# A change to a kernel

A Trainium2 kernel in raw Bass for eight cores. Each change is traced through the code before it is run; then its result is given, and at the end why.

## The inputs

From the reference program:

~~~python
kernel_name = 'mk_adj_resnorm_d2_adj_r2_43e054'
_drawn_inputs = setup_inputs
def setup_inputs(seed: int=0):
    np.random.seed(seed)
    _w = jnp.asarray
    def _rec_inputs():
        import jax
        import jax.numpy as jnp
        _gk = jax.random.key(seed)
        x = -9.806e-05 + 1 * jax.random.normal(jax.random.fold_in(_gk, 1), (4096, 64), jnp.float32)
        _w = (1.0 + jnp.arange(4096, dtype=jnp.float32)) ** (-0.5)
        _w = _w / _w.mean()
        _pij = jnp.clip(0.00195312 * _w[:, None] * _w[None, :], 0.0, 1.0)
        _a = jax.random.uniform(jax.random.fold_in(_gk, 2), (4096, 4096)) < _pij
        adj = _a.astype(jnp.int32)
        return (x, adj)
    x, adj = _rec_inputs()
    def _L0_gnn_setup():
        import jax, jax.numpy as jnp
        import numpy as np
        ALPHA = 0.2
        NEG_BIG = -9000000000000000.0
        key = jax.random.key(seed)
        k1, k2, k3, k4, k5 = jax.random.split(key, 5)
        N, M, F_in, F_out = (4096, 4096, 64, 64)
        item_embs = jax.random.normal(k1, (N, F_in), dtype=jnp.float32)
        entity_embs = jax.random.normal(k2, (M, F_in), dtype=jnp.float32)
        adj = jax.random.randint(k3, (N, M), 0, 2, dtype=jnp.int32)
        W = jax.random.normal(k4, (F_in, F_out), dtype=jnp.float32)
        a = jax.random.normal(k5, (2 * F_out, 1), dtype=jnp.float32)
        return {'item_embs': item_embs, 'entity_embs': entity_embs, 'adj': adj, 'W': W, 'a': a}
    _L0_gnn_all = _L0_gnn_setup()
    _L0_gnn_in = {k: v for k, v in _L0_gnn_all.items() if k in ('entity_embs', 'W', 'a')}
    del _L0_gnn_all
    def _L1_gnn_setup():
        import jax, jax.numpy as jnp
        import numpy as np
        N = 4096
        F_IN = 64
        F_OUT = 64
        ALPHA = 0.2
        NEG_INF = -9000000000000000.0
        key = jax.random.key(seed)
        k1, k2, k3, k4 = jax.random.split(key, 4)
        h = jax.random.normal(k1, (N, F_IN), dtype=jnp.float32)
        adj = jax.random.randint(k2, (N, N), 0, 2, dtype=jnp.int32)
        W = jax.random.normal(k3, (F_OUT, F_IN), dtype=jnp.float32) * (1.0 / np.sqrt(F_IN))
        a = jax.random.normal(k4, (2 * F_OUT,), dtype=jnp.float32) * (1.0 / np.sqrt(2 * F_OUT))
        return {'h': h, 'adj': adj, 'W': W, 'a': a}
    _L1_gnn_all = _L1_gnn_setup()
    _L1_gnn_in = {k: v for k, v in _L1_gnn_all.items() if k in ('W', 'a')}
    del _L1_gnn_all
    return {'x': x, 'adj': adj, 'L0_gnn_entity_embs': _L0_gnn_in['entity_embs'], 'L0_gnn_W': _L0_gnn_in['W'], 'L0_gnn_a': _L0_gnn_in['a'], 'L1_gnn_W': _L1_gnn_in['W'], 'L1_gnn_a': _L1_gnn_in['a']}
def setup_inputs(seed=0):
    import zlib
    import numpy as np
    out = dict(_drawn_inputs(seed))
    spreads = {}
    factors = {}
    for name, (base, spread) in spreads.items():
        noise = np.random.default_rng([zlib.crc32(name.encode()), seed]).standard_normal(out[name].shape)
        drawn = base * np.exp(spread * noise) if base else spread * noise
        out[name] = jnp.asarray(drawn.astype(out[name].dtype))
    for name, factor in factors.items():
        out[name] = (out[name] * factor).astype(out[name].dtype)
    return out
~~~

## The kernel

This version passes the check below. Parts that the changes do not touch are left out, as marked.

~~~python
from contextlib import ExitStack
import concourse.bass as bass
from concourse import mybir
ALU = mybir.AluOpType
ACT = mybir.ActivationFunctionType
AX = mybir.AxisListType
F32 = mybir.dt.float32
BF16 = mybir.dt.bfloat16
I32 = mybir.dt.int32
P = 128
CORES = 8
QUADS = 4
QUAD = P // QUADS
SLOPE = 0.2
EPS = 1e-5
LN2 = 0.6931471805599453
HEIGHT = 1300.0
LARGE = 3e38
BIG = 2.0 ** 60
UNIT = 1.0 / BIG
MASKED = 112.0
WINDOWS = 8
WINDOW = 160.0
TOP = 80.0
OWN_GROUP = 5
CHUNKS = 4
def two_attention_layers(nc, adj, entities, nodes, nodes_T, weights_of_layers, out):
    _, T, F = nodes.shape
    N = T * P
    B = out.shape[0]
    GT = B // P
    G = N // B
    CT = T // CHUNKS
    HALF = P // 2
    OWN = slice(OWN_GROUP * GT, (OWN_GROUP + 1) * GT)
    QUERIES, KEYS = 0, 1
    SLOTS = 3
    BANKS = 5
    PROBS = 20
    STEPS = (G + 1) * T
    FIRST, LAST = G, G + 1
    SPLIT = (OWN_GROUP + 1) * GT
    TILES = (range(T), range(SPLIT), range(SPLIT, T))
    TURN_AT, KEEP_ATTENDED_AT, KEEP_DEN_AT, TURN_DEN_AT = 4, 8, 8, 8
    LATE = (0, 1, G - 1)
    DEN_AT = 17
    GUARD_SUMS_AT, KEEP_SUMS_AT, TURN_GUARD_AT = 16, 20, 20
    GUARD_AT = (17, 24)
    S_AT, KEEP_S_AT = (16, 24), (20, 28)
    U_AT, KEEP_U_AT = (24, 28), (27, 31)
    SUM_AT = 4
    OWN_ROWS_AT, OWN_AT = 15, 16
    EXP_NEG_AT = 25
    WEIGHTS_AT = 15
    OTHERS_AT = (5, 7, 9, 11, 13, 15, 17, 19, 21)
    ATTENDED_ROWS_AT, ROWS_AT = T - 1, (5, 10)
    LAST_ACC_AT, LAST_DEN_AT = 2, 4
    LAST_ROWS_AT, LAST_AT = (3, 7), 9
    LAST_EXP_NEG_AT, LAST_SQUARES_AT, LAST_WEIGHTS_AT = 8, 10, 14
    LAST_SUMS_AT, LAST_KEEP_SUMS_AT, LAST_TURN_AT, LAST_GUARD_AT = 16, 20, 20, 21
    with ExitStack() as ctx:
        def sb(name, shape, dt):
            return ctx.enter_context(nc.sbuf_tensor(name, shape, dt))
        def bank(name, shape):
            return ctx.enter_context(nc.psum_tensor(name, shape, F32))
        def sem(name):
            return ctx.enter_context(nc.semaphore(name))
        edges = sb("edges", [P, SLOTS, T, B], BF16)
        values = [sb("values0", [P, T, F], F32), sb("values1", [P, T, F], F32)]
        x = sb("x", [P, T, F], F32)
        halves = sb("halves", [P, T // 2, F], F32)
        probs = sb("probs", [P, PROBS, B], F32)
        s_row = sb("s_row", [P, 2, B], F32)
        u_rows = sb("u_rows", [P, 2, B], BF16)
        u_wide = sb("u_wide", [P, GT, P], BF16)
        u_whole = sb("u_whole", [P, GT], F32)
        acc_sb = sb("acc_sb", [P, GT, P], F32)
        sums_sb = sb("sums_sb", [P, GT, P], F32)
        attended = sb("attended", [P, 2, GT, P], F32)
        tmp_a = sb("tmp_a", [P, GT, F], F32)
        tmp_b = sb("tmp_b", [P, GT, F], F32)
        nodes_T_sb = sb("nodes_T_sb", [P, B], F32)
        query_weights = sb("query_weights", [P, P], F32)
        diag = sb("diag", [P, B], F32)
        ident = sb("ident", [P, P], F32)
        ident_b = sb("ident_b", [P, P], BF16)
        ones_b = sb("ones_b", [P, P], BF16)
        shift = sb("shift", [P, 2], F32)
        ones = sb("ones", [P, P], F32)
        half = sb("half", [P, 1], F32)
        half_neg = sb("half_neg", [P, GT], F32)
        window_at = sb("window_at", [P, WINDOWS], F32)
        window_log = sb("window_log", [P, 3, WINDOWS], F32)
        w_sb = sb("w_sb", [P, 3 * F + 4], F32)
        w0T_sb, w1_sb = (w_sb[0:F, i * F:(i + 1) * F] for i in range(2))
        w1T_sb = w_sb[:, 2 * F:3 * F]
        a_sb = w_sb[0:F, 3 * F:].rearrange("f (l c) -> f l c", l=2)
        a_rep = sb("a_rep", [F, 2, 2, P], F32)
        w_all = sb("w_all", [P, 2, 2, F], F32)
        w_squares = sb("w_squares", [P, F], F32)
        value_sum = sb("value_sum", [P, 2, F], F32)
        sum_T = sb("sum_T", [F, P], F32)
        d_col = sb("d_col", [P, 2, T], F32)
        nd8_col = sb("nd8_col", [P, 2, T], F32)
        s_col = sb("s_col", [P, T + GT], F32)
        s8_col = sb("s8_col", [P, GT], F32)
        s_over = sb("s_over", [P, T + GT], F32)
        s_rest = sb("s_rest", [P, T + GT], F32)
        ends = sb("ends", [P, 2], F32)
        end_max = sb("end_max", [2, 1], F32)
        end_diag = sb("end_diag", [2, 2], F32)
        span = sb("span", [P, 2, 7], F32)
        z_col = sb("z_col", [P, 2, T], F32)
        z_all = sb("z_all", [P, T, WINDOWS], F32)
        z_new = sb("z_new", [P, GT, WINDOWS], F32)
        guard_weights = sb("guard_weights", [P, 2, T, WINDOWS], BF16)
        den_ones = sb("den_ones", [P, WINDOWS + 1], F32)
        key_sum = sb("key_sum", [P, F], F32)
        found = sb("found", [P, GT, WINDOWS], F32)
        logs = sb("logs", [P, GT, WINDOWS], F32)
        heights = sb("heights", [P, 4, GT], F32)
        u_col = sb("u_col", [P, 2, GT], F32)
        raw_dens = sb("raw_dens", [P, 2, GT], F32)
        last_empty = sb("last_empty", [P, 2, GT], F32)
        last_dens = sb("last_dens", [P, 4, GT], F32)
        last_stats = sb("last_stats", [P, 6, GT], F32)
        pairs_ident = sb("pairs_ident", [P, F], F32)
        den_rows = sb("den_rows", [P, 1], F32)
        key_weight = sb("key_weight", [P, 1], F32)
        parts = sb("parts", [P, 4, GT], F32)
        dens = sb("dens", [P, 3, GT], F32)
        stats = sb("stats", [P, 4, GT], F32)
        score = [bank(f"score{i}", [P, B]) for i in range(BANKS)]
        acc = [bank(f"acc{i}", [P, B]) for i in range(2)]
        sums = bank("sums", [P, B])
        weights_in = sem("weights_in")
        values_in = sem("values_in")
        first_nodes_in = sem("first_nodes_in")
        nodes_in = sem("nodes_in")
        chunk_in = [[sem(f"chunk_in{s}_{c}") for c in range(CHUNKS)] for s in range(SLOTS)]
        nodes_T_in = [sem(f"nodes_T_in{i}") for i in range(2)]
        query_weights_done = sem("query_weights_done")
        query_weights_kept = sem("query_weights_kept")
        rows_spread = sem("rows_spread")
        rows_kept = sem("rows_kept")
        diag_made = sem("diag_made")
        shift0_made = sem("shift0_made")
        u_wide_made = sem("u_wide_made")
        consts_made = sem("consts_made")
        ones_made = sem("ones_made")
        reps_made = sem("reps_made")
        w_done = sem("w_done")
        w_kept = sem("w_kept")
        span1_made = sem("span1_made")
        cols0_made = sem("cols0_made")
        d1_made = sem("d1_made")
        ends_made = sem("ends_made")
        ends_turned = sem("ends_turned")
        end_diag_made = sem("end_diag_made")
        ends_spread = sem("ends_spread")
        ends_kept = sem("ends_kept")
        z0_made = sem("z0_made")
        z1_made = sem("z1_made")
        weights_made = sem("weights_made")
        values_added = sem("values_added")
        sum_T_done = sem("sum_T_done")
        sum_T_kept = sem("sum_T_kept")
        sum_done = sem("sum_done")
        sum_kept = sem("sum_kept")
        primed = sem("primed")
        guard_done = sem("guard_done")
        sums_kept = sem("sums_kept")
        sums_turned = sem("sums_turned")
        guard_read = sem("guard_read")
        scored = sem("scored")
        filled = sem("filled")
        exped = sem("exped")
        used = sem("used")
        counted = sem("counted")
        acc_kept = sem("acc_kept")
        turn_done = sem("turn_done")
        attended_made = sem("attended_made")
        rows_ready = sem("rows_ready")
        rows_summed = sem("rows_summed")
        key_sum_made = sem("key_sum_made")
        den_read = sem("den_read")
        empty_made = sem("empty_made")
        last_empty_made = sem("last_empty_made")
        turners_made = sem("turners_made")
        mean_made = sem("mean_made")
        squared = sem("squared")
        parts_made = sem("parts_made")
        parts_exped = sem("parts_exped")
        den_made = sem("den_made")
        neg_made = sem("neg_made")
        neg_exped = sem("neg_exped")
        spread_var_made = sem("spread_var_made")
        scale_made = sem("scale_made")
        rest_made = sem("rest_made")
        normed = sem("normed")
        stored = sem("stored")
        pool_step = sem("pool_step")
        dve_step = sem("dve_step")
        block = ctx.enter_context(nc.Block())
        def layer_of(n):
            return n // G
        def guard_of(k):
            n, jt = divmod(k, T)
            return n if n < G or jt < SPLIT else LAST
        def first_step(m):
            return m * T if m < LAST else G * T + SPLIT if m == LAST else STEPS
        def part_of(m):
            return max(0, m - G + 1)
        def queries_at(n):
            return slice(n * GT, (n + 1) * GT)
        def edge_slot(n):
            return (n if n < G else OWN_GROUP) % SLOTS
        def edges_come(n):
            return 16 * ((n if n < G else OWN_GROUP) // SLOTS + 1)
        def s_use(n):
            return 2 * n
        def u_use(m):
            return 2 * m + 1 if m < LAST else 2 * G + 2
        def u_cells():
            return u_wide[:, :, :].rearrange("p t (r c) -> p t r c", c=QUAD)
        def window_columns(per_tile, count):
            return per_tile.unsqueeze(2).to_broadcast([P, count, WINDOWS])
        def per_window(row, count):
            return row.unsqueeze(1).to_broadcast([P, count, WINDOWS])
        def wide(column):
            return column.unsqueeze(2).to_broadcast([P, GT, F])
        def over(row, count):
            return row.unsqueeze(1).to_broadcast([P, count, F])
        def guard_bank(m):
            return acc[m % 2] if m - 1 in LATE or m == LAST else sums
        def row_bank(m):
            return acc[1] if m == 0 else acc[m % 2]
        def guard_copy(m):
            return m if m < 2 else 3 if m == 2 else m + 1 if m < FIRST else 10 if m == FIRST else 12
        def den_copy(m):
            return 2 if m == 0 else m + 3 if m < G - 1 else (11, 13, 14)[m - G + 1]
        def sums_out(c):
            return score[0] if c == 14 else acc[(0, 1, 0, 0, 1, 0, 1, 0, 1, 0, 0, 1, 1, 0)[c]]
        def rows_of(g):
            return 3 * g + (g > OWN_GROUP)
        def due(pair, n):
            return pair[n in LATE]
        def turned(m):
            return acc[m % 2][:, B // 2:].rearrange("p (t f) -> p t f", t=GT)
        def turned_den(m):
            return acc[m % 2][:, P:P + GT] if m < LAST else score[0][:, 0:GT]
        def last_room(m):
            rows = attended[:, m % 2, :, :]
            return rows[:, :, 0:F], rows[:, :, F:]
        def by_tile(rows):
            return rows.rearrange("q (t p) -> q t p", t=GT)
        @block.sync
        def _(sp):
            def load_nodes_T(g):
                h = g % 2 * HALF
                sp.dma_start(nodes_T_sb[h:h + HALF, :], nodes_T[g]).then_inc(nodes_T_in[g % 2], 16)
            sp.dma_start(w_sb[:, :], weights_of_layers).then_inc(weights_in, 16)
            sp.dma_start(values[0][:, :, :], entities).then_inc(values_in, 16)
            load_nodes_T(0)
            sp.dma_start(x[:, 0:GT, :], nodes[:, 0:GT, :]).then_inc(first_nodes_in, 16)
            load_nodes_T(1)
            sp.wait_ge(chunk_in[0][CHUNKS - 2], 16)
            sp.dma_start(x[:, GT:T, :], nodes[:, GT:T, :]).then_inc(nodes_in, 16)
            for g in range(2, G):
                sp.wait_ge(rows_spread, s_use(g - 2) + 1)
                load_nodes_T(g)
            sp.wait_ge(normed, G + 1)
            sp.dma_start(out.rearrange("(p t) f -> p t f", t=GT),
                         values[0][:, OWN, :]).then_inc(stored, 16)
            sp.wait_ge(stored, 16)
        @block.gpsimd
        def _(pool):
            steps = [0]
            def mine(ins):
                steps[0] += 1
                ins.then_inc(pool_step, 1)
                pool.wait_ge(pool_step, steps[0])
            def load(g):
                if g >= SLOTS:
                    pool.wait_ge(guard_done, g - SLOTS + 1)
                    pool.wait_ge(scored, T * (g - SLOTS + 1))
                for c in range(CHUNKS):
                    pool.dma_start(edges[:, g % SLOTS, c * CT:(c + 1) * CT, :], adj[g, c]
                                   ).then_inc(chunk_in[g % SLOTS][c], 16)
            def add_values():
                rows, count = values[0], T // 2
                while count >= 1:
                    ins = pool.tensor_tensor(halves[:, 0:count, :], rows[:, 0:count, :],
                                             rows[:, count:2 * count, :], ALU.add)
                    if count == 1:
                        ins.then_inc(values_added, 1)
                    else:
                        mine(ins)
                    rows, count = halves, count // 2
            def bound_keys():
                hi, lo, width, scale = (span[:, 1, i:i + 1] for i in range(4))
                pool.wait_ge(w_kept, 1)
                row, count = w_all[:, 1, KEYS, :], F
                mine(pool.tensor_tensor(w_squares[:, :], row, row, ALU.mult))
                while count > 1:
                    count //= 2
                    mine(pool.tensor_tensor(w_squares[:, 0:count], w_squares[:, 0:count],
                                            w_squares[:, count:2 * count], ALU.add))
                mine(pool.tensor_scalar(lo, w_squares[:, 0:1], 1.02 * F, None, ALU.mult))
                mine(pool.tensor_tensor(hi, lo, half[:, :], ALU.pow))
                mine(pool.tensor_scalar(shift[:, 1:2], hi, (1 + SLOPE) * UNIT, MASKED * UNIT,
                                        ALU.mult, ALU.add))
                mine(pool.tensor_scalar(lo, hi, -1.0, None, ALU.mult))
                mine(pool.tensor_scalar(width, hi, 2.0 / (WINDOW * WINDOWS), 1.0, ALU.mult, ALU.max))
                mine(pool.tensor_tensor(scale, width, half_neg[:, 0:1], ALU.pow))
                mine(pool.tensor_tensor(scale, scale, scale, ALU.mult))
                per_bit, lift, floor = (span[:, 1, i:i + 1] for i in range(4, 7))
                mine(pool.tensor_scalar(per_bit, width, LN2 * 2.0 ** -23, None, ALU.mult))
                mine(pool.tensor_scalar(window_log[:, 2, :], window_log[:, 0, :], width, None, ALU.mult))
                mine(pool.tensor_scalar(lift, width, HEIGHT, hi, ALU.mult, ALU.subtract))
                pool.tensor_tensor(floor, lo, lift, ALU.add).then_inc(span1_made, 1)
                pool.wait_ge(span1_made, 1)
            def summed(ins, count):
                ins.then_inc(rows_ready, 1)
                pool.wait_ge(rows_ready, count)
                pool.wait_ge(rows_summed, count)
            def attend(g):
                here, to = x[:, queries_at(g), :], values[1][:, queries_at(g), :]
                pool.wait_ge(den_made, g + 1)
                pool.wait_ge(sum_kept, 1)
                mine(pool.tensor_tensor(tmp_a[:, :, :], over(value_sum[:, 0, :], GT),
                                        wide(dens[:, 0, :]), ALU.mult))
                pool.tensor_tensor(tmp_a[:, :, :], tmp_a[:, :, :], here, ALU.add
                                   ).then_inc(pool_step, 1)
                steps[0] += 1
                mine(pool.tensor_tensor(tmp_b[:, :, :], attended[:, g % 2, :, 0:F],
                                        attended[:, g % 2, :, F:], ALU.add))
                mine(pool.tensor_tensor(tmp_b[:, :, :], tmp_b[:, :, :], wide(dens[:, 2, :]), ALU.mult))
                pool.tensor_tensor(tmp_b[:, :, :], tmp_b[:, :, :], tmp_a[:, :, :], ALU.add
                                   ).then_inc(neg_made, 1)
                pool.wait_ge(neg_made, g + 1)
                mine(pool.tensor_scalar(to, tmp_b[:, :, :], LARGE, 0.0, ALU.min, ALU.max))
                mine(pool.tensor_tensor(to, to, here, ALU.add))
                pool.wait_ge(neg_exped, g + 1)
                mine(pool.tensor_scalar(tmp_a[:, :, :], tmp_a[:, :, :], 1.0, 0.0, ALU.min, ALU.max))
                pool.tensor_tensor(to, to, tmp_a[:, :, :], ALU.add).then_inc(rows_ready, 1)
            def normalise(g):
                to, at = values[1][:, queries_at(g), :], rows_of(g)
                pool.wait_ge(rows_ready, at + 1)
                pool.wait_ge(rows_summed, at + 1)
                mine(pool.tensor_scalar(stats[:, 1, :], stats[:, 0, :], 1.0 / F, 0.0, ALU.mult, ALU.add))
                mine(pool.tensor_tensor(to, to, wide(stats[:, 1, :]), ALU.subtract))
                summed(pool.tensor_tensor(tmp_b[:, :, :], to, to, ALU.mult), at + 2)
                mine(pool.tensor_scalar(stats[:, 3, :], stats[:, 2, :], 1.0 / F, EPS, ALU.mult,
                                        ALU.add))
                mine(pool.tensor_tensor(stats[:, 1, :], stats[:, 3, :], half_neg[:, :], ALU.pow))
                pool.tensor_tensor(to, to, wide(stats[:, 1, :]), ALU.mult).then_inc(normed, 1)
                pool.wait_ge(normed, g + 1)
# ... lines 359 to 389 left out
            def add_rest():
                rest = halves[:, 0:GT, :]
                pool.wait_ge(last_empty_made, 1)
                pool.wait_ge(sum_kept, 1)
                mine(pool.tensor_tensor(rest, over(value_sum[:, 0, :], GT), wide(last_empty[:, 0, :]),
                                        ALU.mult))
                pool.tensor_tensor(rest, rest, x[:, queries_at(G - 1), :], ALU.add
                                   ).then_inc(rest_made, 1)
            def normalise_last():
                to = values[1][:, queries_at(G - 1), :]
                pool.wait_ge(z1_made, G)
                pool.wait_ge(squared, 1)
                mine(pool.tensor_tensor(to, to, wide(last_stats[:, 1, :]), ALU.add))
                pool.tensor_tensor(to, to, wide(last_stats[:, 4, :]), ALU.mult).then_inc(normed, 1)
                pool.wait_ge(normed, G)
            def take_power(count):
                pool.wait_ge(spread_var_made, count)
                pool.tensor_tensor(last_stats[:, 4, :], last_stats[:, 3, :], half_neg[:, :], ALU.pow
                                   ).then_inc(scale_made, 1)
# ... lines 409 to 441 left out
        def _(act):
            def make_weights0():
                act.wait_ge(z0_made, 1)
                nc.scalar.activation(guard_weights[:, 0, :, :], z_all[:, :, :], ACT.Exp
                                     ).then_inc(weights_made, 1)
            def make_weights1(g):
                act.wait_ge(z1_made, g + 1)
                nc.scalar.activation(guard_weights[:, 1, queries_at(g), :], z_new[:, :, :],
                                     ACT.Exp).then_inc(weights_made, 1)
            def exp_step(k):
                act.wait_ge(filled, k + 1)
                if k >= PROBS:
                    act.wait_ge(counted, (k - PROBS) // QUADS + 1)
                n, jt = divmod(k, T)
                nc.scalar.activation(probs[:, k % PROBS, :], score[k % BANKS][:, :], ACT.Exp,
                                     bias=d_col[:, layer_of(n), jt:jt + 1], scale=BIG
                                     ).then_inc(exped, 1)
            def keep_s(n):
                act.wait_ge(rows_spread, s_use(n) + 1)
                if n >= 2:
                    act.wait_ge(scored, first_step(n - 1))
                if n == 0:
                    act.wait_ge(shift0_made, 1)
                if n == G:
                    nc.scalar.copy(s_row[:, n % 2, :], row_bank(n)[:, :]).then_inc(rows_kept, 1)
                else:
                    nc.scalar.activation(s_row[:, n % 2, :], row_bank(n)[:, :], ACT.Identity,
                                         bias=shift[:, 0:1]).then_inc(rows_kept, 1)
            def keep_u(m):
                act.wait_ge(rows_spread, u_use(m) + 1)
                if m >= 2:
                    act.wait_ge(filled, first_step(m - 1))
                nc.scalar.copy(u_rows[:, m % 2, :], row_bank(m)[:, :]).then_inc(rows_kept, 1)
            def keep_acc(m):
                act.wait_ge(used, m + 1)
                if m >= 1:
                    act.wait_ge(turn_done, m)
                nc.scalar.copy(acc_sb[:, :, :], by_tile(acc[m % 2][:, :])).then_inc(acc_kept, 1)
            def keep_attended(m):
                act.wait_ge(turn_done, m + 1)
                if m >= 2:
                    act.wait_ge(normed, m - 1)
                nc.scalar.copy(attended[:, m % 2, :, :], by_tile(acc[m % 2][:, :])
                               ).then_inc(attended_made, 1)
            def keep_sums(guard=None, den=None):
                rows, at = sums, 0
                if guard is not None:
                    act.wait_ge(guard_done, guard + 1)
                    rows, at = guard_bank(guard), guard_copy(guard)
                if den is not None:
                    act.wait_ge(counted, first_step(den + 1) // QUADS)
                    at = den_copy(den)
                if at > 0:
                    act.wait_ge(sums_turned, at)
                nc.scalar.copy(sums_sb[:, :, :], by_tile(rows[:, :])).then_inc(sums_kept, 1)
            def exp_neg(n):
                act.wait_ge(neg_made, n + 1)
                nc.scalar.activation(tmp_a[:, :, :], tmp_b[:, :, :], ACT.Exp).then_inc(neg_exped, 1)
            def exp_last(m):
                act.wait_ge(neg_made, min(m, G) + 1)
                room, exps = last_room(m)
                nc.scalar.activation(exps, room, ACT.Exp).then_inc(neg_exped, 1)
            def square_last(n, rows):
                act.wait_ge(mean_made, n - G + 2)
                _, room = last_room(n if n < G else LAST)
                for t in range(GT):
                    last = nc.scalar.activation(room[:, t, :], rows[:, t, :], ACT.Square, scale=0.125,
                                                bias=last_stats[:, 2, t:t + 1],
                                                accum_out=last_stats[:, 5, t:t + 1])
                last.then_inc(squared, 1)
            def exp_parts():
                act.wait_ge(parts_made, 1)
                nc.scalar.activation(parts[:, 2:4, :], parts[:, 2:4, :], ACT.Exp
                                     ).then_inc(parts_exped, 1)
            def keep_sum_T():
                act.wait_ge(sum_T_done, 1)
                nc.scalar.copy(sum_T[:, :], acc[FIRST % 2][0:F, 0:P]).then_inc(sum_T_kept, 1)
            def keep_sum():
                act.wait_ge(sum_done, 1)
                nc.scalar.copy(value_sum[:, 0, :], acc[1][:, P:P + F]).then_inc(sum_kept, 1)
            keep_s(0)
            make_weights0()
            keep_sums(guard=0)
            keep_u(0)
            for k in range(STEPS):
                n, jt = divmod(k, T)
                if n > 0 and jt == (TURN_AT if n < G else LAST_ACC_AT):
                    keep_acc(n - 1)
                if n == G and jt == LAST_DEN_AT:
                    keep_sums(den=G - 1)
                if 0 < n < G and jt == KEEP_ATTENDED_AT:
                    keep_attended(n - 1)
                if 0 < n < G and jt == KEEP_DEN_AT:
                    keep_sums(guard=None if n in LATE else n + 1, den=n - 1)
                if n in LATE and jt == KEEP_SUMS_AT:
                    keep_sums(guard=n + 1)
                if n == 0 and jt == SUM_AT + QUADS:
                    keep_sum()
                if n >= 2 and jt == (WEIGHTS_AT if n < G else LAST_WEIGHTS_AT - 1):
                    make_weights1(n - 2)
                if 0 < n < G and jt == EXP_NEG_AT:
                    exp_neg(n - 1)
                if n == G:
                    if jt == LAST_EXP_NEG_AT:
                        exp_last(G - 1)
                    if jt == LAST_SQUARES_AT:
                        square_last(G - 1, values[1][:, queries_at(G - 1), :])
                    if jt == LAST_WEIGHTS_AT:
                        make_weights1(G - 1)
                    if jt == LAST_KEEP_SUMS_AT:
                        keep_sums(guard=LAST)
                    if jt == SPLIT:
                        keep_u(LAST)
                    if jt == SPLIT + 2:
                        keep_acc(FIRST)
                    if jt == SPLIT + 4:
                        keep_sums(den=FIRST)
                    if jt == SPLIT + 7:
                        keep_sum_T()
                if n < G and jt == due(KEEP_S_AT, n):
                    keep_s(n + 1)
                if n < G and jt == due(KEEP_U_AT, n):
                    keep_u(n + 1)
                exp_step(k)
            exp_parts()
            keep_sums(den=LAST)
            keep_acc(LAST)
            exp_last(LAST)
            square_last(G, values[0][:, OWN, :])
        @block.vector
        def _(dve):
            steps = [0]
            def step(ins):
                ins.then_inc(dve_step, 1)
                steps[0] += 1
                return steps[0]
            def mine(ins):
                dve.wait_ge(dve_step, step(ins))
            products = probs[:, 0:T * F // B, :].rearrange("p k b -> p (k b)").rearrange(
                "p (t f) -> p t f", f=F)
            few_products = attended[:, :, :, :].rearrange("p m t (h f) -> p (m t h) f", f=F)
            def project(rows, which, to, room):
                mine(dve.tensor_tensor(room, rows, over(w_all[:, 0, which, :], rows.shape[1]),
                                       ALU.mult))
                return dve.tensor_reduce(to, room, AX.X, ALU.add)
            def other_queries():
                room = few_products.shape[1] // 2
                dve.wait_ge(nodes_in, 16)
                for first in range(GT, T, room):
                    tiles = slice(first, min(first + room, T))
                    at = step(dve.tensor_tensor(few_products[:, 0:tiles.stop - first, :], x[:, tiles, :],
                                                over(w_all[:, 0, QUERIES, :], tiles.stop - first),
                                                ALU.mult))
                    yield
                    dve.wait_ge(dve_step, at)
                    at = step(dve.tensor_reduce(s_col[:, tiles],
                                                few_products[:, 0:tiles.stop - first, :],
                                                AX.X, ALU.add))
                    yield
                    dve.wait_ge(dve_step, at)
                offsets(0, slice(GT, T))
                yield
            def offsets(layer, tiles):
                s = s_col[:, tiles]
                step(dve.tensor_scalar(s_over[:, tiles], s, span[:, layer, 5:6], None, ALU.subtract))
                step(dve.tensor_scalar(s_rest[:, tiles], s, SLOPE * UNIT, shift[:, layer:layer + 1],
                                       ALU.mult, ALU.subtract))
            def key_range():
                d, z = d_col[:, 0, :], z_col[:, 0, :]
                hi, lo, width, scale = (span[:, 0, i:i + 1] for i in range(4))
                dve.tensor_reduce(ends[:, 0:1], d, AX.X, ALU.max).then_inc(ends_made, 1)
                mine(dve.tensor_reduce(ends[:, 1:2], d, AX.X, ALU.min))
                dve.tensor_scalar(ends[:, 1:2], ends[:, 1:2], -1.0, None, ALU.mult
                                  ).then_inc(ends_made, 1)
                dve.wait_ge(ends_turned, 1)
                mine(dve.tensor_reduce(end_max[:, :], sums[0:2, 0:P], AX.X, ALU.max))
                dve.tensor_scalar(end_diag[:, :], ident[0:2, 0:2], end_max[:, :], None, ALU.mult
                                  ).then_inc(end_diag_made, 1)
                dve.wait_ge(ends_spread, 1)
                dve.tensor_copy(hi, sums[:, 0:1]).then_inc(ends_kept, 1)
                dve.tensor_scalar(lo, sums[:, 1:2], -1.0, None, ALU.mult).then_inc(ends_kept, 1)
                dve.wait_ge(ends_kept, 2)
                mine(dve.scalar_tensor_tensor(out=shift[:, 0:1], in0=lo, scalar=-SLOPE, in1=hi,
                                              op0=ALU.mult, op1=ALU.add))
                dve.tensor_scalar(shift[:, 0:1], shift[:, 0:1], MASKED, UNIT, ALU.add, ALU.mult
                                  ).then_inc(shift0_made, 1)
                mine(dve.tensor_tensor(width, hi, lo, ALU.subtract))
                mine(dve.tensor_scalar(width, width, 1.0 / (WINDOW * WINDOWS), 1.0,
                                       ALU.mult, ALU.max))
                mine(dve.reciprocal(scale, width))
                mine(dve.tensor_scalar(z, d, hi, scale, ALU.subtract, ALU.mult))
                mine(dve.tensor_tensor(z_all[:, :, :], window_columns(z, T),
                                       per_window(window_at[:, :], T), ALU.add))
                dve.tensor_scalar(z_all[:, :, :], z_all[:, :, :], TOP, None, ALU.min
                                  ).then_inc(z0_made, 1)
                dve.wait_ge(shift0_made, 1)
                dve.tensor_scalar(nd8_col[:, 0, :], d, -(1 - SLOPE) * UNIT, shift[:, 0:1],
                                  ALU.mult, ALU.add).then_inc(cols0_made, 1)
                per_bit, lift, floor = (span[:, 0, i:i + 1] for i in range(4, 7))
                step(dve.tensor_scalar(per_bit, width, LN2 * 2.0 ** -23, None, ALU.mult))
                step(dve.tensor_scalar(window_log[:, 1, :], window_log[:, 0, :], width, None, ALU.mult))
                mine(dve.tensor_scalar(lift, width, HEIGHT, hi, ALU.mult, ALU.subtract))
                mine(dve.tensor_tensor(floor, lo, lift, ALU.add))
            def guard(m):
                layer, tiles = m // G, queries_at(min(m, G))
                per_bit, floor = span[:, layer, 4:5], span[:, layer, 6:7]
                z, t, top = (heights[:, i, :] for i in range(3))
                dve.wait_ge(sums_turned, guard_copy(m) + 1)
                dve.tensor_reduce(found[:, :, :],
                                  by_tile(sums_out(guard_copy(m))[:, :]).rearrange(
                                      "p t (q c) -> p t c q", q=QUADS)[:, :, 0:WINDOWS, :],
                                  AX.X, ALU.add).then_inc(guard_read, 1)
                yield
                dve.wait_ge(guard_read, m + 1)
                at = step(dve.scalar_tensor_tensor(out=logs[:, :, :], in0=found[:, :, :].bitcast(I32),
                                                   scalar=per_bit,
                                                   in1=per_window(window_log[:, 1 + layer, :], GT),
                                                   op0=ALU.mult, op1=ALU.add))
                yield
                dve.wait_ge(dve_step, at)
                at = step(dve.scalar_tensor_tensor(out=logs[:, :, :], in0=found[:, :, :], scalar=0.0,
                                                   in1=logs[:, :, :], op0=ALU.is_gt, op1=ALU.mult))
                yield
                dve.wait_ge(dve_step, at)
                at = step(dve.tensor_reduce(z, logs[:, :, :], AX.X, ALU.max))
                yield
                dve.wait_ge(dve_step, at)
                if m == G - 1:
                    step(dve.tensor_scalar(last_empty[:, 1, :], z, 1.0, float(N), ALU.is_le, ALU.mult))
                    dve.tensor_scalar(last_empty[:, 0, :], z, 1.0, 1.0 / N, ALU.is_le, ALU.mult
                                      ).then_inc(last_empty_made, 1)
                if m >= G:
                    dve.tensor_scalar(parts[:, m - G, :], z, 1.0, BIG, ALU.is_le, ALU.mult
                                      ).then_inc(empty_made, 1)
                at = step(dve.scalar_tensor_tensor(out=t, in0=z, scalar=floor, in1=s_over[:, tiles],
                                                   op0=ALU.max, op1=ALU.add))
                yield
                dve.wait_ge(dve_step, at)
                at = step(dve.scalar_tensor_tensor(out=top, in0=t, scalar=SLOPE, in1=t,
                                                   op0=ALU.mult, op1=ALU.max))
                yield
                dve.wait_ge(dve_step, at)
                if m >= 1:
                    dve.wait_ge(rows_spread, u_use(m - 1) + 1)
                step(dve.scalar_tensor_tensor(out=u_whole[:, :], in0=top, scalar=-UNIT,
                                              in1=s_rest[:, tiles], op0=ALU.mult, op1=ALU.add))
                at = step(dve.scalar_tensor_tensor(
                    out=u_cells()[:, :, :, 0], in0=top.unsqueeze(2).to_broadcast([P, GT, QUADS]),
                    scalar=-UNIT, in1=s_rest[:, tiles].unsqueeze(2).to_broadcast([P, GT, QUADS]),
                    op0=ALU.mult, op1=ALU.add))
                yield
                dve.wait_ge(dve_step, at)
# ... lines 694 to 700 left out
            def score_step(k):
# ... lines 702 to 708 left out
                if jt % CT == 0:
                    dve.wait_ge(chunk_in[edge_slot(n)][jt // CT], edges_come(n))
                if k >= BANKS:
                    dve.wait_ge(exped, k - BANKS + 1)
# ... lines 713 to 716 left out
            def read_den(m):
                at = den_copy(m)
                dve.wait_ge(sums_turned, at + 1)
                dve.tensor_reduce(raw_dens[:, m % 2, :],
                                  by_tile(sums_out(at)[:, :]).rearrange(
                                      "p t (q c) -> p t q c", q=QUADS)[:, :, :, WINDOWS],
                                  AX.X, ALU.add).then_inc(den_read, 1)
            def safe_den(n, raw):
                if n > 0:
# ... lines 726 to 736 left out
            def denominators(n):
                read_den(n)
                yield
                dve.wait_ge(den_read, n + 1)
                yield from safe_den(n, raw_dens[:, n % 2, :])
            def last_denominator():
                dve.wait_ge(last_empty_made, 1)
                dve.wait_ge(sums_turned, den_copy(G - 1) + 1)
                dve.tensor_tensor(last_dens[:, 0, :], turned_den(G - 1), last_empty[:, 1, :], ALU.add
                                  ).then_inc(den_read, 1)
                yield
                dve.wait_ge(den_read, G)
                at = step(dve.reciprocal(last_dens[:, 1, :], last_dens[:, 0, :]))
                yield
                dve.wait_ge(dve_step, at)
            def weigh_values(m, by, rest):
                room, _ = last_room(m)
                dve.wait_ge(turn_done, m + 1)
                for t in range(GT):
                    last = dve.scalar_tensor_tensor(out=room[:, t, :], in0=turned(m)[:, t, :],
                                                    scalar=by[:, t:t + 1], in1=rest[:, t, :],
                                                    op0=ALU.mult, op1=ALU.add)
                last.then_inc(neg_made, 1)
            def add_elu(n, m, here, to):
                room, exps = last_room(m)
                mean, scaled = last_stats[:, 1, :], last_stats[:, 2, :]
                dve.wait_ge(neg_made, n + 1)
                at = step(dve.scalar_tensor_tensor(out=to, in0=room, scalar=0.0, in1=here,
                                                   op0=ALU.max, op1=ALU.add))
                yield
# ... lines 767 to 771 left out
                dve.wait_ge(dve_step, at)
                at = step(dve.tensor_reduce(last_stats[:, 0, :], to, AX.X, ALU.add))
                yield
                dve.wait_ge(dve_step, at)
# ... lines 776 to 779 left out
            def spread_var(n):
                dve.wait_ge(squared, n - G + 2)
                dve.tensor_scalar(last_stats[:, 3, :], last_stats[:, 5, :], EPS, None, ALU.add
                                  ).then_inc(spread_var_made, 1)
            def make_keys():
# ... lines 785 to 790 left out
                dve.wait_ge(dve_step, at)
                at = step(dve.tensor_reduce(dots, tmp_b[:, :, :], AX.X, ALU.add))
                yield
                spread_var(G - 1)
# ... lines 795 to 818 left out
            def last_results():
                yield from last_denominator()
                dve.wait_ge(rest_made, 1)
                weigh_values(G - 1, last_dens[:, 1, :], halves[:, 0:GT, :])
                yield
                yield from add_elu(G - 1, G - 1, x[:, queries_at(G - 1), :],
                                   values[1][:, queries_at(G - 1), :])
                yield from make_keys()
# ... lines 827 to 871 left out
            def finish():
                to = values[0][:, OWN, :]
                for _ in add_elu(G, LAST, values[1][:, OWN, :], to):
                    pass
                spread_var(G)
                dve.wait_ge(mean_made, 2)
                dve.wait_ge(scale_made, 2)
                for t in range(GT):
                    last = dve.tensor_scalar(to[:, t, :], to[:, t, :], last_stats[:, 1, t:t + 1],
                                             last_stats[:, 4, t:t + 1], ALU.add, ALU.mult)
                last.then_inc(normed, 1)
            def sum_rows(g, which):
                dve.wait_ge(rows_ready, rows_of(g) + which + 1)
                rows = values[1][:, queries_at(g), :] if which == 0 else tmp_b[:, :, :]
                to = (stats[:, 0, :], stats[:, 2, :], d_col[:, 1, queries_at(g)],
                      s_col[:, queries_at(G)])[which]
                dve.tensor_reduce(to, rows, AX.X, ALU.add).then_inc(rows_summed, 1)
            def own_queries_row():
                dve.wait_ge(rows_summed, rows_of(OWN_GROUP) + 4)
                offsets(1, queries_at(G))
                at = step(dve.tensor_scalar(s8_col[:, :], s_col[:, queries_at(G)], (1 - SLOPE) * UNIT,
                                            shift[:, 1:2], ALU.mult, ALU.add))
                yield
                dve.wait_ge(dve_step, at)
                dve.tensor_tensor(by_tile(diag[:, :]), ident[:, :].unsqueeze(1).to_broadcast([P, GT, P]),
                                  s8_col[:, :].unsqueeze(2).to_broadcast([P, GT, P]),
                                  ALU.mult).then_inc(diag_made, 1)
            def make_turners():
                dve.wait_ge(consts_made, 1)
                dve.wait_ge(w_kept, 1)
                step(dve.tensor_tensor(pairs_ident[:, :], ident[:, 0:F], ident[:, F:], ALU.add))
                step(dve.tensor_reduce(key_weight[:, :], w_all[:, 1, KEYS, :], AX.X, ALU.add))
                dve.tensor_reduce(den_rows[:, :],
                                  ident[:, :].rearrange("p (q c) -> p c q", q=QUADS)[:, WINDOWS, :],
                                  AX.X, ALU.add).then_inc(turners_made, 1)
            dve.memset(ones[:, :], 1.0).then_inc(ones_made, 1)
            dve.memset(ones_b[:, :], 1.0).then_inc(ones_made, 1)
# ... lines 909 to 931 left out
            dve.wait_ge(first_nodes_in, 16)
            mine(project(x[:, 0:GT, :], QUERIES, s_col[:, 0:GT], products[:, 0:GT, :]))
            offsets(0, slice(0, GT))
            make_turners()
            dve.wait_ge(primed, 1)
# ... lines 937 to 941 left out
            for k in range(STEPS):
# ... lines 943 to 945 left out
                if k == 0:
                    others = other_queries()
                if k in OTHERS_AT:
                    next(others, None)
                if jt == 0:
# ... lines 951 to 986 left out
        def _(pe):
            def guard_sums(m):
# ... lines 989 to 993 left out
                if m == LAST:
                    pe.wait_ge(neg_made, G)
                tiles = TILES[part]
                for jt in tiles:
                    if part == 0 and jt == 0:
                        pe.wait_ge(weights_made, 1)
                    if part > 0 and jt % GT == 0:
                        pe.wait_ge(weights_made, 2 + jt // GT)
                    if jt % CT == 0:
                        pe.wait_ge(chunk_in[edge_slot(n)][jt // CT], edges_come(n))
                    q = jt % QUADS
                    last = pe.matmul(guard_bank(m)[q * QUAD:q * QUAD + WINDOWS, :],
                                     guard_weights[:, min(part, 1), jt, :],
                                     edges[:, edge_slot(n), jt, :],
                                     start=jt < tiles[0] + QUADS, stop=jt > tiles[-1] - QUADS)
                last.then_inc(guard_done, 1)
            def turn_sums(c):
                pe.wait_ge(sums_kept, c + 1)
                for m in range(G - 1):
                    if c == den_copy(m):
                        pe.wait_ge(attended_made, m + 1)
                for m in (2, FIRST, LAST):
                    if c == guard_copy(m):
                        pe.wait_ge(den_read, m - 1)
                for t in range(GT):
                    last = pe.transpose(by_tile(sums_out(c)[:, :])[:, t, :], sums_sb[:, t, :], ident[:, :])
                last.then_inc(sums_turned, 1)
            def fill(k):
                m, r = guard_of(k), k % QUADS * QUAD
                if k == first_step(m):
                    pe.wait_ge(rows_kept, u_use(m) + 1)
                pe.wait_ge(scored, k + 1)
                pe.matmul(score[k % BANKS][:, :], ones_b[r:r + QUAD, :], u_rows[r:r + QUAD, m % 2, :],
                          start=False, stop=True, skip_group_check=True).then_inc(filled, 1)
# ... lines 1028 to 1043 left out
            def count(b):
                m = guard_of(b * QUADS)
                if b * QUADS == first_step(m):
                    pe.wait_ge(sums_kept, den_copy(m - 1) + 1 if m > 0 else 1)
                for q in range(QUADS):
                    last = pe.matmul(sums[q * QUAD:q * QUAD + WINDOWS + 1, :], den_ones[:, :],
                                     probs[:, (b * QUADS + q) % PROBS, :],
                                     start=b * QUADS == first_step(m),
                                     stop=(b + 1) * QUADS == first_step(m + 1))
                last.then_inc(counted, 1)
            def use_quad(k):
                for i in range(QUADS if k >= 0 else 0):
                    use(k + i)
            def count_quad(k):
                if k >= 0:
                    count(k // QUADS)
# ... lines 1060 to 1072 left out
            def turn_den(m):
                pe.wait_ge(sums_kept, den_copy(m) + 1)
                for t in range(GT):
                    last = pe.matmul(turned_den(m)[:, t:t + 1], sums_sb[:, t, :], den_rows[:, :],
                                     start=True, stop=True)
                last.then_inc(sums_turned, 1)
            def sum_over_partitions():
                pe.wait_ge(values_added, 1)
                pe.matmul(acc[1][:, P:P + F], ones[:, :], halves[:, 0, :], start=True, stop=True
                          ).then_inc(sum_done, 1)
            def spread_s(n):
                h = n % 2 * HALF
                pe.wait_ge(nodes_T_in[n % 2], 16 * (n // 2 + 1))
                if n > 0:
                    pe.wait_ge(guard_read, n + 1)
                pe.matmul(row_bank(n)[:, :], query_weights[h:h + HALF, :], nodes_T_sb[h:h + HALF, :],
                          start=True, stop=True).then_inc(rows_spread, 1)
            def spread_own_s():
                pe.wait_ge(diag_made, 1)
                pe.wait_ge(guard_read, FIRST + 1)
                pe.matmul(row_bank(G)[:, :], ones[:, :], diag[:, :], start=True, stop=True
                          ).then_inc(rows_spread, 1)
            def spread_u(m):
                pe.wait_ge(u_wide_made, m + 1)
                pe.wait_ge(rows_kept, u_use(m))
                for t in range(GT):
                    last = pe.matmul(by_tile(row_bank(m)[:, :])[:, t, :], u_wide[:, t, :], ident_b[:, :],
                                     start=True, stop=True)
                last.then_inc(rows_spread, 1)
            def sum_results():
                pe.wait_ge(key_sum_made, 1)
                pe.wait_ge(acc_kept, FIRST + 1)
                pe.matmul(acc[FIRST % 2][0:F, 0:P], key_sum[:, :], ones[:, :], start=True, stop=True
                          ).then_inc(sum_T_done, 1)
            def weigh_sum():
                pe.wait_ge(sum_T_kept, 1)
                pe.matmul(acc[FIRST % 2][:, P + F:2 * P], sum_T[:, :], w1T_sb[0:F, :], start=True,
                          stop=True).then_inc(sum_done, 1)
            def fills(k, tiles):
                for i in tiles:
                    fill(k + i)
            def beside(n, jt):
# ... lines 1115 to 1208 left out
def order(core):
    return [(core - OWN_GROUP + i) % CORES for i in range(CORES)]
def kernel(x, adj, L0_gnn_entity_embs, L0_gnn_W, L0_gnn_a, L1_gnn_W, L1_gnn_a):
# ... lines 1212 to 1217 left out
    N, F = x.shape
    B, T = N // CORES, N // P
# ... lines 1220 to 1222 left out
    GT = B // P
    blocks = adj.reshape(CORES, P, GT, CORES, P, GT)
    def by_partition(rows, seq):
        return rows.reshape(CORES, P, GT, F)[seq].transpose(1, 0, 2, 3).reshape(P, T, F)
    def given(core):
        seq = order(core)
        mine = blocks[seq][:, :, :, seq].transpose(0, 3, 4, 5, 2, 1)
        mine = mine.reshape(CORES, CHUNKS, CORES // CHUNKS, P, GT, B).transpose(0, 1, 3, 2, 4, 5)
        return {
            "adj": mine.reshape(CORES, CHUNKS, P, T // CHUNKS, B),
            "entities": by_partition(e, seq),
            "nodes": by_partition(x, seq),
            "nodes_T": x.reshape(CORES, P, GT, F)[seq].transpose(0, 3, 2, 1).reshape(CORES, F, B),
            "weights_of_layers": weights,
        }
# ... lines 1238 to 1240 left out
    args = {k[3:-5]: nc.dram_tensor(k, a.shape, _mybir.dt.from_np(a.dtype), kind="ExternalInput").ap()
            for k, a in arrays[0].items()}
    out = nc.dram_tensor("out_dram", (B, F), _mybir.dt.from_np(x.dtype), kind="ExternalOutput").ap()
# ... lines 1244 to 1247 left out
~~~

## The check

Each version is built for the chip and then run in the instruction-level simulator with its race detector on. The run must end, and the outputs must be finite and agree with the reference within bounds. A version can fail by a data race, a semaphore race, a deadlock, NaN or inf, wrong values, a read of memory that it has not written, or a refusal by the build. The simulator fills memory that was never written with NaN and refuses most reads of bytes that still belong to an earlier tile.

## Change 1, to the kernel above

~~~diff
--- before.py
+++ after.py
@@ -52,7 +52,7 @@
     OWN_ROWS_AT, OWN_AT = 15, 16
     EXP_NEG_AT = 25
     WEIGHTS_AT = 15
-    OTHERS_AT = (5, 7, 9, 11, 13, 15, 17, 19, 21)
+    OTHERS_AT = (9, 12, 15, T + 2, T + 4, T + 6, T + 8, T + 10, T + 12, T + 14, T + 15, T + 16)
     ATTENDED_ROWS_AT, ROWS_AT = T - 1, (5, 10)
     LAST_ACC_AT, LAST_DEN_AT = 2, 4
     LAST_ROWS_AT, LAST_AT = (3, 7), 9
@@ -137,6 +137,7 @@
         values_in = sem("values_in")
         first_nodes_in = sem("first_nodes_in")
         nodes_in = sem("nodes_in")
+        rest_nodes_in = sem("rest_nodes_in")
         chunk_in = [[sem(f"chunk_in{s}_{c}") for c in range(CHUNKS)] for s in range(SLOTS)]
         nodes_T_in = [sem(f"nodes_T_in{i}") for i in range(2)]
         query_weights_done = sem("query_weights_done")
@@ -263,9 +264,11 @@
             sp.dma_start(values[0][:, :, :], entities).then_inc(values_in, 16)
             load_nodes_T(0)
             sp.dma_start(x[:, 0:GT, :], nodes[:, 0:GT, :]).then_inc(first_nodes_in, 16)
+            sp.wait_ge(chunk_in[0][CHUNKS - 1], 16)
+            sp.dma_start(x[:, GT:3 * GT, :], nodes[:, GT:3 * GT, :]).then_inc(nodes_in, 16)
             load_nodes_T(1)
-            sp.wait_ge(chunk_in[0][CHUNKS - 2], 16)
-            sp.dma_start(x[:, GT:T, :], nodes[:, GT:T, :]).then_inc(nodes_in, 16)
+            sp.wait_ge(chunk_in[1][CHUNKS - 1], 16)
+            sp.dma_start(x[:, 3 * GT:T, :], nodes[:, 3 * GT:T, :]).then_inc(rest_nodes_in, 16)
             for g in range(2, G):
                 sp.wait_ge(rows_spread, s_use(g - 2) + 1)
                 load_nodes_T(g)
@@ -588,19 +591,20 @@
                 room = few_products.shape[1] // 2
                 dve.wait_ge(nodes_in, 16)
                 for first in range(GT, T, room):
+                    if first == GT + room:
+                        dve.wait_ge(rest_nodes_in, 16)
                     tiles = slice(first, min(first + room, T))
-                    at = step(dve.tensor_tensor(few_products[:, 0:tiles.stop - first, :], x[:, tiles, :],
+                    here = few_products[:, room:room + tiles.stop - first, :]
+                    at = step(dve.tensor_tensor(here, x[:, tiles, :],
                                                 over(w_all[:, 0, QUERIES, :], tiles.stop - first),
                                                 ALU.mult))
                     yield
                     dve.wait_ge(dve_step, at)
-                    at = step(dve.tensor_reduce(s_col[:, tiles],
-                                                few_products[:, 0:tiles.stop - first, :],
-                                                AX.X, ALU.add))
+                    at = step(dve.tensor_reduce(s_col[:, tiles], here, AX.X, ALU.add))
                     yield
                     dve.wait_ge(dve_step, at)
-                offsets(0, slice(GT, T))
-                yield
+                    offsets(0, tiles)
+                    yield
             def offsets(layer, tiles):
                 s = s_col[:, tiles]
                 step(dve.tensor_scalar(s_over[:, tiles], s, span[:, layer, 5:6], None, ALU.subtract))
~~~

### Trace

**Step 1: the diff, hunk by hunk.**
- Hunk 1: `OTHERS_AT` goes from nine values up to 21 to `(9, 12, 15, T + 2, ... T + 16)`, twelve values. It sets when `next(others, None)` runs on VectorE.
- Hunk 2: a new semaphore, `rest_nodes_in`.
- Hunk 3: the SP queue. The DMA of `x[:, GT:T, :]` becomes two, `x[:, GT:3 * GT, :]` on `nodes_in` and `x[:, 3 * GT:T, :]` on `rest_nodes_in`. The first follows a wait on `chunk_in[0][3]`, the second a wait on `chunk_in[1][3]`. `load_nodes_T(1)` now sits between them.
- Hunk 4: `other_queries` waits on `rest_nodes_in` at one trip, uses rows `room:` of `few_products` (SBUF `attended`), and issues `offsets` per trip into `s_over` and `s_rest`.

No PSUM bank is touched.

**Step 2: the numbers.** N=4096, T=32, F=64, B=512, GT=4, G=8, CT=8, STEPS=288. `attended` is `[P, 2, 4, 128]`, so `few_products` is `[P, 16, 64]` and `room` is 8. Rows 8 to 15 are exactly `attended[:, 1, :, :]`; the old rows 0 to 7 were `attended[:, 0, :, :]`.

**Step 3: do the resumptions match the yields?** `range(4, 32, 8)` gives first = 4, 12, 20, 28, so tiles are 4:12, 12:20, 20:28 and 28:32. Each trip yields after the multiply, after the reduce and after `offsets`: twelve yields.
- k=9 multiply, 12 reduce, 15 offsets for 4:12.
- k=34, 36, 38 for 12:20.
- k=40, 42, 44 for 20:28.
- k=46, 47, 48 for 28:32.

Twelve entries serve twelve yields, and the last `offsets` is issued at k=48. All columns 4 to 31 are covered once.

**Step 4: shapes and legality.** On full trips `here = few_products[:, 8:16, :]` is `[P, 8, 64]`, like `x[:, tiles, :]` and `over(w_all..., 8)`. On the last trip it is `few_products[:, 8:12, :]`, `[P, 4, 64]`, with count 4. The reduce writes `s_col[:, 28:32]`, `[P, 4]`. Both inputs of the multiply are fp32 in SBUF and start at partition 0, so the quadrant hazard on the Trainium skill's VectorE page does not arise.

**Step 5: is each part of x landed before it is read?** Trip one reads x tiles 4:12 after `dve.wait_ge(nodes_in, 16)`, and the DMA on that semaphore writes `GT:3 * GT` = 4:12. At first=12, `first == GT + room` holds (4+8), so `rest_nodes_in` is waited before tiles 12:20; trips three and four come later on the same engine. Each semaphore carries one DMA, and the full 16 is waited for, which the skill's DMA page says is the only value meaning that all data landed.

Other printed readers include Pool's `attend(g)` and `add_rest`, and VectorE's last results. `attend(1)` waits `den_made` 2; denominators of query group 1 need its probabilities, which end at k=63, so VectorE has passed both node waits by then. `attend(3)`, the first to need tile 12, is later still. `attend(0)` reads only x tiles 0:4, under `first_nodes_in`, unchanged. `add_rest` reads 28:32 after `last_empty_made`, a VectorE increment from `guard(7)`. The order reaches Pool through VectorE.

**Step 6: does the scratch in attended[:, 1] collide with ACT?** The late schedule now spans k=40, where `keep_attended(0)` writes `attended[:, 0, :, :]` (n=1, jt=8). With the old rows that would overlap the third trip; rows 8 to 15 are disjoint from it. The next writer, `keep_attended(1)`, is at n=2, jt=8, so k=72.

Is the last scratch read ordered before that write? The reduce is issued at k=47. At k=48 the generator resumes with `dve.wait_ge(dve_step, at)`, so `scored` increments after that follow the reduce's completion. ACT's `exp_step(71)` waits `act.wait_ge(filled, k + 1)`, and `fill(71)` waits `pe.wait_ge(scored, k + 1)`, i.e. 72. ACT therefore reaches k=72 only behind the reduce. The last rooms in `attended[:, 1]` belong to n=8, later again. Pool's `attend(0)` reads `attended[:, g % 2]` with g=0, the other half.

**Step 7: reuse of the scratch between trips, and the VectorE pipeline.** Multiply to reduce: `dve.wait_ge(dve_step, at)` stands between. Reduce to `offsets`, which reads `s_col`: the same wait. The next multiply overwrites `here` after `offsets`, so the reduce that read it has already been waited for. The skill warns that VectorE's drain does not protect a read-after-write; here semaphores stand in its place.

**Step 8: are s_over and s_rest ready for each guard?** `guard(1)` reads columns 4:8 at or after k=24 (`due(GUARD_AT, 0)` is 24); they are issued at k=15. `guard(2)` reads 8:12 near k=56, also from k=15. `guard(3)` reads 12:16 near k=81, from k=38. `guard(7)` reads 28:32 in n=6, from k=48. Each guard waits on `dve_step` values taken after those steps (the `logs` and `z` instructions), and both `offsets` instructions count through `step`. Such a wait covers the offset increments too. `offsets` for G uses columns 32:36, separate.

**Step 9: can the new SP waits close a cycle?** VectorE at k=9 waits `nodes_in`, which SP issues after `chunk_in[0][3]`. That is the fourth DMA of `load(0)`, which has no gate since g < SLOTS. `guard_sums(0)` needs all four chunks of slot 0 too, and ACT's `keep_sums(guard=0)` stands before its loop.

VectorE at k=34 waits `rest_nodes_in`, behind `chunk_in[1][3]`. `load(1)` has no gate inside `load`. Pool's main sequence is left out. However, `guard(1)` at k=24 waits for turned sums of `guard_sums(1)`, which itself waits for every chunk of slot 1, so `chunk_in[1][3]` is required before k=34 anyway.

`load_nodes_T(1)` follows only `chunk_in[0][3]`; `spread_s(1)` needs it around k=24. `load_nodes_T(2)` follows `chunk_in[1][3]` and `rows_spread` 1; `spread_s(2)` is around k=56. The chain only runs forward.

**Step 10: can a later increment meet the new SP waits?** `chunk_in[0][3]` is incremented again by `load(3)`, which waits `scored` 32. VectorE passes k=9 only after `nodes_in`, which SP issues after its wait, so that increment is ordered behind it. `chunk_in[1][3]` is incremented again by `load(4)`, gated by `scored` 64, behind VectorE's k=34 wait on `rest_nodes_in`, itself behind SP's wait. Both waits for 16 have a single source.

**Step 11: space.** No SBUF tensor grows. The declarations list under a hundred semaphores, against the 256 on the core, of which some are reserved.

**Step 12: weighing.** No fault is found. The riskiest new access is the scratch in `attended[:, 1]` up to k=47 against `keep_attended(1)` at k=72; it closes by the `dve_step` wait at k=48 with `pe.wait_ge(scored, k + 1)` in `fill`. Some doubt remains over unprinted setup and main-loop lines. The forecast is that the version passes.

Verdict before the run: it passes the check (chance of passing: 91 in 100).

### Result

The version passed the check. It also gave the right result on a Trainium2 chip.

## Why change 1 passed

A near version failed with a semaphore race:

~~~text
SemaphoreRace: DVE (I-1731) waits for semaphore $103 nodes_in >= 16, which can be met by SP (I-57) (incremented it to 16) and also by SP (I-60) (incremented it to 32): on hardware the wait may pass after either.
~~~

From that version to this one:

~~~diff
--- before.py
+++ after.py
@@ -138,4 +138,5 @@
         first_nodes_in = sem("first_nodes_in")
         nodes_in = sem("nodes_in")
+        rest_nodes_in = sem("rest_nodes_in")
         chunk_in = [[sem(f"chunk_in{s}_{c}") for c in range(CHUNKS)] for s in range(SLOTS)]
         nodes_T_in = [sem(f"nodes_T_in{i}") for i in range(2)]
@@ -268,5 +269,5 @@
             load_nodes_T(1)
             sp.wait_ge(chunk_in[1][CHUNKS - 1], 16)
-            sp.dma_start(x[:, 3 * GT:T, :], nodes[:, 3 * GT:T, :]).then_inc(nodes_in, 16)
+            sp.dma_start(x[:, 3 * GT:T, :], nodes[:, 3 * GT:T, :]).then_inc(rest_nodes_in, 16)
             for g in range(2, G):
                 sp.wait_ge(rows_spread, s_use(g - 2) + 1)
@@ -592,7 +593,7 @@
                 for first in range(GT, T, room):
                     if first == GT + room:
-                        dve.wait_ge(nodes_in, 32)
+                        dve.wait_ge(rest_nodes_in, 16)
                     tiles = slice(first, min(first + room, T))
-                    here = few_products[:, 0:tiles.stop - first, :]
+                    here = few_products[:, room:room + tiles.stop - first, :]
                     at = step(dve.tensor_tensor(here, x[:, tiles, :],
                                                 over(w_all[:, 0, QUERIES, :], tiles.stop - first),
~~~

The semaphore for the x loads is the place that breaks most easily. The load of tiles 4:32 is now two DMAs, 4:12 and 12:32, and SP does not wait for the first to land before issuing the second; between them stand `load_nodes_T(1)` and `sp.wait_ge(chunk_in[1][CHUNKS - 1], 16)`.

The near version put both on `nodes_in`. The message names the result: the wait for 16 on DVE (I-1731) could be met by SP I-57 or by I-60, which takes the count to 32. That wait is `dve.wait_ge(nodes_in, 16)`. The deciding rule is in the message and in the Trainium skill's DMA page: a shared count does not show which in-flight DMA has landed, because the engines finish independently.

Here `.then_inc(rest_nodes_in, 16)` and `dve.wait_ge(rest_nodes_in, 16)` give each DMA its own count, so 16 on `nodes_in` can only mean tiles 4:12. The second wait stands at `first == GT + room`, 12, before any read of 12:32.

The other changed line, `here = few_products[:, room:...]`, moves the scratch to `attended[:, 1]`. With rows from 0, the multiply at k=40 would likely race `keep_attended(0)`, due at k=40, and the one at k=46 would write rows that Pool's `attend(0)` reads (not run alone). Now the next writer is `keep_attended(1)` at k=72, behind `pe.wait_ge(scored, k + 1)`.

The trace in hindsight. The forecast was right. Step 5 decided it: one DMA per semaphore, each waited for at its full 16, with the second wait placed before tile 12. Step 6 closed the other real risk, the scratch against `keep_attended(0)` at k=40 and `keep_attended(1)` at k=72. The counts hold on recounting: twelve yields, the last resumption at k=48, 81 declared semaphores. Step 12 ranks the scratch as the riskiest access, while the near version's message named the semaphore. Step 9 relied on Pool's left-out main sequence, and step 6 on the left-out place of the `scored` increment. The pass shows no deadlock and no race there in the simulator; the separate chip result was also right.

To carry over. When one DMA is split in two that can be in flight together, check that each part that is waited for alone has its own semaphore, and that the wait for the later part stands before the first read of its rows. When work is moved later in a loop, check its scratch against the writers that now fall in the same steps.
